# AdaLN + Mamba + MoE kernel in hand-synchronised Bass: moving the zero-fill source and re-laying the expert output buffers in the shared arena, with ordering waits in the scan and the MLP

A Trainium2 kernel in raw Bass, reviewed for correctness before it was run.

## The reference

~~~python
import numpy as np
import jax
import jax.numpy as jnp
def _softmax(x, axis=-1):
    return jax.nn.softmax(x, axis=axis)
def _gelu(x):
    return jax.nn.gelu(x, approximate=True)
def _silu(x):
    return jax.nn.silu(x)
def _sigmoid(x):
    return jax.nn.sigmoid(x)
def _layernorm(x, axis=-1, eps=1e-05):
    m = jnp.mean(x, axis=axis, keepdims=True)
    v = jnp.var(x, axis=axis, keepdims=True)
    return (x - m) / jnp.sqrt(v + eps)
def _scatter_add(tgt, idx, src, axis=0):
    return tgt.at[idx].add(src)
def _segment_sum(src, seg, n):
    return jax.ops.segment_sum(src, seg, n)
kernel_name = 'mk_adaln_d1_jaxref_r8_a74041'
def setup_inputs(seed: int=0):
    np.random.seed(seed)
    _w = jnp.asarray
    def _L0_attn_setup():
        import jax, jax.numpy as jnp
        import numpy as np
        D_MODEL = 128
        D_STATE = 16
        D_CONV = 4
        EXPAND = 2
        D_INNER = EXPAND * D_MODEL
        DT_RANK = D_MODEL // 16
        B, L = (2, 128)
        EPS = 1e-06
        def _rmsnorm(x, w):
            ss = jnp.sum(x * x, axis=-1, keepdims=True)
            return w * x / jnp.sqrt(ss + EPS)
        def _mamba(x, in_proj_w, conv_w, conv_b, x_proj_w, dt_proj_w, dt_proj_b, A_log, Dp, out_proj_w):
            xz = jnp.einsum('bld,ed->ble', x, in_proj_w)
            xm, z = jnp.split(xz, 2, axis=-1)
            xc = jnp.transpose(xm, (0, 2, 1))
            xc = jax.lax.conv_general_dilated(xc, conv_w, window_strides=(1,), padding=[(D_CONV - 1, 0)], feature_group_count=D_INNER)
            xc = xc + conv_b[None, :, None]
            u = jax.nn.silu(jnp.transpose(xc, (0, 2, 1)))
            dbc = jnp.einsum('bld,ed->ble', u, x_proj_w)
            dt = dbc[..., :DT_RANK]
            Bm = dbc[..., DT_RANK:DT_RANK + D_STATE]
            Cm = dbc[..., DT_RANK + D_STATE:]
            delta = jax.nn.softplus(jnp.einsum('blr,dr->bld', dt, dt_proj_w) + dt_proj_b)
            A = -jnp.exp(A_log)
            dA = jnp.exp(delta[..., None] * A)
            dBu = delta[..., None] * Bm[:, :, None, :] * u[..., None]
            def step(h, inp):
                dA_t, dBu_t, C_t = inp
                h = dA_t * h + dBu_t
                y = jnp.einsum('bdn,bn->bd', h, C_t)
                return (h, y)
            h0 = jnp.zeros((x.shape[0], D_INNER, D_STATE), x.dtype)
            _, ys = jax.lax.scan(step, h0, (dA.swapaxes(0, 1), dBu.swapaxes(0, 1), Cm.swapaxes(0, 1)))
            y = ys.swapaxes(0, 1) + u * Dp
            y = y * jax.nn.silu(z)
            return jnp.einsum('ble,de->bld', y, out_proj_w)
        key = jax.random.key(seed)
        ks = jax.random.split(key, 12)
        def rn(k, shape, scale=0.02):
            return jax.random.normal(k, shape, jnp.float32) * scale
        A_log = jnp.log(jnp.broadcast_to(jnp.arange(1, D_STATE + 1, dtype=jnp.float32), (D_INNER, D_STATE)))
        return {'x': jax.random.normal(ks[0], (B, L, D_MODEL), jnp.float32), 'norm1_w': jnp.ones((D_MODEL,), jnp.float32), 'norm2_w': jnp.ones((D_MODEL,), jnp.float32), 'in_proj_w': rn(ks[1], (2 * D_INNER, D_MODEL)), 'conv_w': rn(ks[2], (D_INNER, 1, D_CONV), 0.1), 'conv_b': jnp.zeros((D_INNER,), jnp.float32), 'x_proj_w': rn(ks[3], (DT_RANK + 2 * D_STATE, D_INNER)), 'dt_proj_w': rn(ks[4], (D_INNER, DT_RANK), 0.1), 'dt_proj_b': rn(ks[5], (D_INNER,), 0.1), 'A_log': A_log, 'D': jnp.ones((D_INNER,), jnp.float32), 'out_proj_w': rn(ks[6], (D_MODEL, D_INNER)), 'mlp_w1': rn(ks[7], (4 * D_MODEL, D_MODEL)), 'mlp_b1': jnp.zeros((4 * D_MODEL,), jnp.float32), 'mlp_w2': rn(ks[8], (D_MODEL, 4 * D_MODEL)), 'mlp_b2': jnp.zeros((D_MODEL,), jnp.float32)}
    _L0_attn_in = _L0_attn_setup()
    def _L0_ffn_setup():
        import math
        import jax, jax.numpy as jnp
        import numpy as np
        B, T, D, N, H = (8, 256, 128, 16, 256)
        CAP_FACTOR = 1.25
        key = jax.random.key(seed)
        ks = jax.random.split(key, 4)
        x = jax.random.normal(ks[0], (B, T, D), jnp.float32)
        Wg = jax.random.normal(ks[1], (D, N), jnp.float32) * D ** (-0.5)
        W1 = jax.random.normal(ks[2], (N, D, H), jnp.float32) * D ** (-0.5)
        b1 = jnp.zeros((N, H), jnp.float32)
        W2 = jax.random.normal(ks[3], (N, H, D), jnp.float32) * H ** (-0.5)
        b2 = jnp.zeros((N, D), jnp.float32)
        return {'x': x, 'Wg': Wg, 'W1': W1, 'b1': b1, 'W2': W2, 'b2': b2}
    _L0_ffn_in = _L0_ffn_setup()
    _L0_c = _w((lambda *s: np.random.randn(*s).astype(np.float32) * 0.05)(8, 128))
    _L0_wmod = _w((lambda *s: np.random.randn(*s).astype(np.float32) * 0.05)(128, 6 * 128) * 128 ** (-0.5))
    _d = {'L0_attn_x': _L0_attn_in['x'], 'L0_attn_norm1_w': _L0_attn_in['norm1_w'], 'L0_attn_norm2_w': _L0_attn_in['norm2_w'], 'L0_attn_in_proj_w': _L0_attn_in['in_proj_w'], 'L0_attn_conv_w': _L0_attn_in['conv_w'], 'L0_attn_conv_b': _L0_attn_in['conv_b'], 'L0_attn_x_proj_w': _L0_attn_in['x_proj_w'], 'L0_attn_dt_proj_w': _L0_attn_in['dt_proj_w'], 'L0_attn_dt_proj_b': _L0_attn_in['dt_proj_b'], 'L0_attn_A_log': _L0_attn_in['A_log'], 'L0_attn_D': _L0_attn_in['D'], 'L0_attn_out_proj_w': _L0_attn_in['out_proj_w'], 'L0_attn_mlp_w1': _L0_attn_in['mlp_w1'], 'L0_attn_mlp_b1': _L0_attn_in['mlp_b1'], 'L0_attn_mlp_w2': _L0_attn_in['mlp_w2'], 'L0_attn_mlp_b2': _L0_attn_in['mlp_b2'], 'L0_ffn_Wg': _L0_ffn_in['Wg'], 'L0_ffn_W1': _L0_ffn_in['W1'], 'L0_ffn_b1': _L0_ffn_in['b1'], 'L0_ffn_W2': _L0_ffn_in['W2'], 'L0_ffn_b2': _L0_ffn_in['b2'], 'L0_c': _L0_c, 'L0_wmod': _L0_wmod}
    _x0 = _d['L0_attn_x']
    _d['L0_attn_x'] = jax.random.normal(jax.random.fold_in(jax.random.key(seed), 1), (8, 256, 128), dtype=_x0.dtype)
    del _x0
    return _d
def reference(L0_attn_x, L0_attn_norm1_w, L0_attn_norm2_w, L0_attn_in_proj_w, L0_attn_conv_w, L0_attn_conv_b, L0_attn_x_proj_w, L0_attn_dt_proj_w, L0_attn_dt_proj_b, L0_attn_A_log, L0_attn_D, L0_attn_out_proj_w, L0_attn_mlp_w1, L0_attn_mlp_b1, L0_attn_mlp_w2, L0_attn_mlp_b2, L0_ffn_Wg, L0_ffn_W1, L0_ffn_b1, L0_ffn_W2, L0_ffn_b2, L0_c, L0_wmod):
    def _L0_attn_ref(x, norm1_w, norm2_w, in_proj_w, conv_w, conv_b, x_proj_w, dt_proj_w, dt_proj_b, A_log, D, out_proj_w, mlp_w1, mlp_b1, mlp_w2, mlp_b2):
        import jax, jax.numpy as jnp
        import numpy as np
        D_MODEL = 128
        D_STATE = 16
        D_CONV = 4
        EXPAND = 2
        D_INNER = EXPAND * D_MODEL
        DT_RANK = D_MODEL // 16
        B, L = (2, 128)
        EPS = 1e-06
        def _rmsnorm(x, w):
            ss = jnp.sum(x * x, axis=-1, keepdims=True)
            return w * x / jnp.sqrt(ss + EPS)
        def _mamba(x, in_proj_w, conv_w, conv_b, x_proj_w, dt_proj_w, dt_proj_b, A_log, Dp, out_proj_w):
            xz = jnp.einsum('bld,ed->ble', x, in_proj_w)
            xm, z = jnp.split(xz, 2, axis=-1)
            xc = jnp.transpose(xm, (0, 2, 1))
            xc = jax.lax.conv_general_dilated(xc, conv_w, window_strides=(1,), padding=[(D_CONV - 1, 0)], feature_group_count=D_INNER)
            xc = xc + conv_b[None, :, None]
            u = jax.nn.silu(jnp.transpose(xc, (0, 2, 1)))
            dbc = jnp.einsum('bld,ed->ble', u, x_proj_w)
            dt = dbc[..., :DT_RANK]
            Bm = dbc[..., DT_RANK:DT_RANK + D_STATE]
            Cm = dbc[..., DT_RANK + D_STATE:]
            delta = jax.nn.softplus(jnp.einsum('blr,dr->bld', dt, dt_proj_w) + dt_proj_b)
            A = -jnp.exp(A_log)
            dA = jnp.exp(delta[..., None] * A)
            dBu = delta[..., None] * Bm[:, :, None, :] * u[..., None]
            def step(h, inp):
                dA_t, dBu_t, C_t = inp
                h = dA_t * h + dBu_t
                y = jnp.einsum('bdn,bn->bd', h, C_t)
                return (h, y)
            h0 = jnp.zeros((x.shape[0], D_INNER, D_STATE), x.dtype)
            _, ys = jax.lax.scan(step, h0, (dA.swapaxes(0, 1), dBu.swapaxes(0, 1), Cm.swapaxes(0, 1)))
            y = ys.swapaxes(0, 1) + u * Dp
            y = y * jax.nn.silu(z)
            return jnp.einsum('ble,de->bld', y, out_proj_w)
        h = x + _mamba(_rmsnorm(x, norm1_w), in_proj_w, conv_w, conv_b, x_proj_w, dt_proj_w, dt_proj_b, A_log, D, out_proj_w)
        hn = _rmsnorm(h, norm2_w)
        m = jax.nn.gelu(jnp.einsum('bld,fd->blf', hn, mlp_w1) + mlp_b1, approximate=False)
        m = jnp.einsum('blf,df->bld', m, mlp_w2) + mlp_b2
        return h + m
    def _L0_ffn_ref(x, Wg, W1, b1, W2, b2):
        import math
        import jax, jax.numpy as jnp
        import numpy as np
        B, T, D, N, H = (8, 256, 128, 16, 256)
        CAP_FACTOR = 1.25
        b, t, d = x.shape
        n = Wg.shape[1]
        bt = b * t
        cap = math.ceil(CAP_FACTOR * bt / n)
        logits = jnp.einsum('btd,dn->btn', x, Wg)
        probs = jax.nn.softmax(logits, axis=-1)
        top1_val = probs.max(axis=-1).reshape(bt)
        top1_idx = probs.argmax(axis=-1).reshape(bt)
        x_flat = x.reshape(bt, d)
        masked = jnp.where(top1_idx[None, :] == jnp.arange(n)[:, None], top1_val[None, :], -jnp.inf)
        vals, idx = jax.lax.top_k(masked, cap)
        valid = jnp.isfinite(vals)
        xe = x_flat[idx]
        h = jax.nn.gelu(jnp.einsum('ncd,ndh->nch', xe, W1) + b1[:, None, :])
        out = jnp.einsum('nch,nhd->ncd', h, W2) + b2[:, None, :]
        safe_idx = jnp.where(valid, idx, bt)
        y_flat = x_flat.at[safe_idx.reshape(-1)].set(out.reshape(-1, d), mode='drop')
        return y_flat.reshape(b, t, d)
    x = L0_attn_x
    mod = (_silu(L0_c) @ L0_wmod).reshape(L0_c.shape[0], 6, 1, -1)
    sa, ca, ga, sb, cb, gb = (mod[:, 0], mod[:, 1], mod[:, 2], mod[:, 3], mod[:, 4], mod[:, 5])
    ga = (2 * (ga >= 0) - 1) * jnp.maximum(jnp.abs(ga), 0.25)
    gb = (2 * (gb >= 0) - 1) * jnp.maximum(jnp.abs(gb), 0.25)
    h = _layernorm(x, axis=-1) * (1 + ca) + sa
    x = x + ga * _L0_attn_ref(h, L0_attn_norm1_w, L0_attn_norm2_w, L0_attn_in_proj_w, L0_attn_conv_w, L0_attn_conv_b, L0_attn_x_proj_w, L0_attn_dt_proj_w, L0_attn_dt_proj_b, L0_attn_A_log, L0_attn_D, L0_attn_out_proj_w, L0_attn_mlp_w1, L0_attn_mlp_b1, L0_attn_mlp_w2, L0_attn_mlp_b2)
    h = _layernorm(x, axis=-1) * (1 + cb) + sb
    x = x + gb * _L0_ffn_ref(h, L0_ffn_Wg, L0_ffn_W1, L0_ffn_b1, L0_ffn_W2, L0_ffn_b2)
    return x
_drawn_inputs = setup_inputs
def setup_inputs(seed=0):
    import zlib
    import numpy as np
    out = dict(_drawn_inputs(seed))
    spreads = {'L0_attn_norm1_w': (1.0, 0.6),
     'L0_attn_norm2_w': (1.0, 0.6),
     'L0_attn_conv_b': (0.0, 0.8),
     'L0_attn_D': (1.0, 0.6),
     'L0_attn_mlp_b1': (0.0, 0.499),
     'L0_attn_mlp_b2': (0.0, 0.1),
     'L0_ffn_b1': (0.0, 0.491),
     'L0_ffn_b2': (0.0, 0.329)}
    factors = {'L0_attn_in_proj_w': 8.0,
     'L0_attn_conv_w': 8.0,
     'L0_attn_x_proj_w': 8.0,
     'L0_attn_dt_proj_w': 8.0,
     'L0_attn_dt_proj_b': 8.0,
     'L0_attn_A_log': 8.0,
     'L0_attn_out_proj_w': 8.0,
     'L0_attn_mlp_w1': 8.0,
     'L0_attn_mlp_w2': 3.405}
    for name, (base, spread) in spreads.items():
        noise = np.random.default_rng([zlib.crc32(name.encode()), seed]).standard_normal(out[name].shape)
        drawn = base * np.exp(spread * noise) if base else spread * noise
        out[name] = jnp.asarray(drawn.astype(out[name].dtype))
    for name, factor in factors.items():
        out[name] = (out[name] * factor).astype(out[name].dtype)
    return out
~~~

## The kernel before

This version failed with a data race:

~~~text
RaceCondition: Single-core race (core 0)
WRITE(arena) without proper synchronization with prior op READ(arena) that updates dram_zeroed to 80, but this WRITE only waited on dram_zeroed >= 0. The prior op is SDMA packets on HWDGE queue of SP (qSPDynamicHW) engines 0,1,2,3,4,5,6,7,8,9,10,11,12,13,14,15 (#21 on engine 0).
Prior Instruction I-74 :  SP DMACopy out=[dt.float32@xe_rows_set+6160:[[7700, 128], [1, 1540]]] in=[dt.float32@arena_set+8192:[[15872, 128], [1, 1540]]] queue=qSPDynamicHW mode=Copy oob_is_err=True cce_op=AluOpType.bypass single_packet=False ant_dge_precooked=True  update:S[dram_zeroed]+=16
Current Instruction I-1420 : DVE TensorScalarPtr wait:S[decay_ok]>=1 out=[dt.float32@arena_set+8192:[[15872, 128], [1, 512]]] in=[dt.float32@ps_set+1024:[[4096, 128], [1, 512]], 0, dt.float32@arena_set+6144:[[15872, 128], [1, 512]]] op0=AluOpType.mult reverse0=False op1=AluOpType.add reverse1=False apply_transpose=False is_tensor_scalar_addr=False is_scalar_tensor_tensor=True is_tensor_tensor_scan=True negate_second_output=False  update:S[scanned]++1
~~~

Parts that the change does not touch are left out, as marked.

~~~python
from contextlib import ExitStack
import concourse.bass as bass
from concourse import mybir
F32 = mybir.dt.float32
BF16 = mybir.dt.bfloat16
U32 = mybir.dt.uint32
ALU = mybir.AluOpType
ACT = mybir.ActivationFunctionType
AX_X = mybir.AxisListType.X
P = 128
NB, T = 8, 256
D = 128
DI = 2 * D
NH = DI // P
NS = 16
RANK = D // 16
TAPS = 4
F = 4 * D
FB = F // P
TOK = NB * T
NT = TOK // P
CH = 512
NC = TOK // CH
TC = CH // P
BC = CH // T
NE, H = 16, 256
CAP = -(-5 * TOK // (4 * NE))
SLOTS = NE * CAP
ST = SLOTS // P
G = RANK + 2 * NS
PARTS = 3
W_PAY = 3 * D + 1
SA, CA, GA, SB, CB, GB = range(6)
FAR = 8192.0
STEPS = NS
def adaln_mamba_moe(nc, a, out, xe_dram, dbg):
    with ExitStack() as ctx:
        def sb(name, shape, dt=F32):
            return ctx.enter_context(nc.sbuf_tensor(name, shape, dt))
        def sem(name):
            return ctx.enter_context(nc.semaphore(name))
# ... lines 42 to 54 left out
        c_t = sb("c_t", [D, PARTS * NB])
        w_mod = sb("w_mod", [D, 6 * D])
        consts = sb("consts", [P, 3 * P + 2 * NS + 64])
        ident = consts[:, 0:P]
        earlier = consts[:, P:2 * P]
        token1 = consts[:, 2 * P:2 * P + NT]
        prefer = consts[:, 2 * P + NT:2 * P + NT + NE]
        o_ = 2 * P + NT + NE
        sel_rows = consts[0:PARTS * G, o_:o_ + 2 * NS]
        o_ += 2 * NS
        sel_batch = consts[0:PARTS * NB, o_:o_ + NB]
        o_ += NB
        cut_g = consts[0:PARTS * G, o_:o_ + 2]
        cut_m = consts[0:PARTS * NB, o_ + 2:o_ + 4]
        half = consts[:, o_ + 4:o_ + 4 + TC]
        ones = sb("ones", [1, P])
        id16 = sb("id16", [P, P], BF16)
        sel = sb("sel", [PARTS * G, 2 * NS, P], BF16)
        bsel = sb("bsel", [PARTS * NB, NB, P], BF16)
        neg_a = sb("neg_a", [P, NH, NS])
        silu_c = sb("silu_c", [D, PARTS * NB])
        mod = sb("mod", [PARTS * NB, 6 * D])
        mod_hi = sb("mod_hi", [PARTS * NB, 6 * D], BF16)
        mod_t = sb("mod_t", [PARTS * NB, 6 * D])
        mod_parts = sb("mod_parts", [PARTS * NB, 6 * D], BF16)
        mod_b = sb("mod_b", [P, NB, 5 * D])
        bn = sb("bn", [P, TC, 6])
        mv = sb("mv", [P, TC, 2])
        ss = sb("ss", [P, TC])
        rs = sb("rs", [P, TC])
        h = sb("h", [P, TC, D])
        hn = sb("hn", [P, TC, D])
        h_t = sb("h_t", [D, CH])
        pay = sb("pay", [P, NT, W_PAY])
        base = sb("base", [P, TC, D])
        logits = sb("logits", [P, NT, NE])
        arena = sb("arena", [P, 15872])
        at = [0]
        def take(n):
            at[0] += n
            assert at[0] <= 15872, at[0]
            return arena[:, at[0] - n:at[0]]
        u = take(NH * CH).rearrange("p (h t) -> p h t", h=NH)
        zg = take(NH * CH).rearrange("p (h t) -> p h t", h=NH)
        delta = take(NH * CH).rearrange("p (h t) -> p h t", h=NH)
        du = take(NH * CH).rearrange("p (h t) -> p h t", h=NH)
        soft = take(NH * CH).rearrange("p (h t) -> p h t", h=NH)
        b_rows = take(2 * CH).rearrange("p (k t) -> p k t", k=2)
        drive = take(2 * NH * CH).rearrange("p (k t) -> p k t", k=2)
        state = take(2 * NH * CH).rearrange("p (k t) -> p k t", k=2)
        part = take(2 * NH * CH).rearrange("p (k t) -> p k t", k=2)
        m_t = take(FB * CH).rearrange("p (f t) -> p f t", f=FB)
        at[0] = 0
        xe = take(ST * W_PAY).rearrange("p (s w) -> p s w", w=W_PAY)
        xe_t = take(SLOTS)
        o_t = take(SLOTS)
        fin = take(2 * 4 * D).rearrange("p (k s d) -> p k s d", k=2, s=4)
        g_t = take(2 * 2 * CAP).rearrange("p (k h s) -> p k h s", k=2, h=2)
        dbc_hi = sb("dbc_hi", [PARTS * G, CH], BF16)
        dbc_t = sb("dbc_t", [PARTS * G, CH])
        dbc_parts = sb("dbc_parts", [PARTS * G, CH], BF16)
        dt_rows = sb("dt_rows", [RANK, CH])
        at[0] = 0
        sm = take(NT * NE).rearrange("p (t e) -> p t e", e=NE)
        hot = take(NT * NE).rearrange("p (t e) -> p t e", e=NE)
        msk = take(NT * NE).rearrange("p (t e) -> p t e", e=NE)
        msk_r = take(NT * NE).rearrange("p (t e) -> p t e", e=NE)
        m_parts = take(NT * PARTS * NE // 2).bitcast(BF16).rearrange("p (t k e) -> p t k e", k=PARTS, e=NE)
        h_parts = take(NT * PARTS * NE // 2).bitcast(BF16).rearrange("p (t k e) -> p t k e", k=PARTS, e=NE)
        m_rows = take(TOK // 2)[0:PARTS * NE, :].bitcast(BF16)
        h_rows = take(TOK // 2)[0:PARTS * NE, :].bitcast(BF16)
        junk = take(TOK).bitcast(BF16).rearrange("p (k t) -> p k t", k=2)
        junk2 = take(2 * P).rearrange("p (k t) -> p k t", k=2)
        top = sb("top", [P, NT])
        first = sb("first", [P, NT])
        cnt = sb("cnt", [P, NT, 3])
        slot_f = sb("slot_f", [P, NT, 4])
        slot = sb("slot", [P, NT], U32)
        tok_f = sb("tok_f", [P, ST, 2])
        tok = sb("tok", [P, ST], U32)
        zeros = state.rearrange("p k t -> p (k t)")[:, 0:4 * W_PAY]
        ps = ctx.enter_context(nc.psum_tensor("ps", [P, 8, CH], F32))
        bank_b, bank_c = ps[:, 0, :], ps[:, 1, :]
        decay = ps[:, 2:4, :]
        ysum = ps[:, 4:6, :]
        side = [ps[:, 6, :], ps[:, 7, :]]
        block = ctx.enter_context(nc.Block())
        S = {n: sem(n) for n in (
            "ld_mod", "ld_const", "ld_w", "ld_m", "ld_e", "dram_zeroed", "base_out", "rows_out", "xe_in", "rg_in", "final_out",
            "silu_c_ok", "mod_mm", "mod_raw", "mod_hi_ok", "mod_parts_ok", "mod_bc", "mod_bc_copied", "mod_bc_copied_v",
            "gate_rows", "sel_ok", "decay_zeroed", "neg_a_ok",
            "ln_var", "ln_rstd", "rms_ss", "rms_rs", "hn_ok", "hn_tr", "h_t_ok",
            "xm_mm", "conv0", "conv_ok", "u_ok", "z_mm", "z_ok", "dbc_mm", "dbc_copied", "dbc_r1", "dbc_mid", "dbc_ok",
            "dt_ok", "dp_mm", "dp_abs", "dp_max", "dp_ln", "delta_ok", "du_ok",
            "b_bcast", "b_copied", "drive_ok", "decay_ok", "scanned", "c_bcast", "weighted", "summed",
            "y_read", "yg_ok", "op_mm", "h2_ok", "rms2_ss", "rms2_rs", "hn2_ok", "hn2_tr", "h2_t_ok", "f1_mm", "gelu_ok",
            "f2_mm", "f2_read", "ln2_var", "ln2_rstd", "hm_ok", "hm_tr", "hm_t_ok", "lg_mm", "lg_ok", "base_ok", "x1_ok",
            "e_exp", "e_d", "parts_ok", "hid_ok", "rt_tr", "rt_rows", "row_mm", "ranked", "slot_ok", "zero_ok",
            "xt_tr", "xt_ok", "e1_mm", "e1_ok", "e2_mm", "e2_ok", "o_tr", "fin_ok", "tok_ok",
            "dve_step", "act_step", "pool_step")}
        S["ld_x"] = [sem(f"ld_x{c}") for c in range(NC)]
        def chunk(c):
            return slice(TC * c, TC * (c + 1))
        @block.sync
        def _(sp):
            sp.dma_start(c_t[:], a["c_t"]).then_inc(S["ld_mod"], 16)
            sp.dma_start(w_mod[:], a["w_mod"]).then_inc(S["ld_mod"], 16)
            sp.dma_start(consts[:], a["consts"]).then_inc(S["ld_const"], 16)
            for c in range(NC):
                sp.dma_start(x[:, chunk(c), :], a["x"][:, chunk(c), :]).then_inc(S["ld_x"][c], 16)
                if c == 0:
                    sp.dma_start(cols[:], a["cols"]).then_inc(S["ld_w"], 16)
                    sp.dma_start(chan[:], a["chan"]).then_inc(S["ld_w"], 16)
                    sp.dma_start(w_in[:], a["w_in"]).then_inc(S["ld_w"], 16)
                    sp.dma_start(w_xp[:], a["w_xp"]).then_inc(S["ld_w"], 16)
                    sp.dma_start(w_dt[:], a["w_dt"]).then_inc(S["ld_w"], 16)
            sp.dma_start(w_out[:], a["w_out"]).then_inc(S["ld_m"], 16)
# ... lines 172 to 176 left out
            rows = xe_dram.rearrange("(p s) w -> p (s w)", p=P)
            for s in range(0, ST, 4):
                sp.dma_start(rows[:, s * W_PAY:(s + 4) * W_PAY], zeros).then_inc(S["dram_zeroed"], 16)
            sp.dma_start(w_e1[:], a["w_e1"]).then_inc(S["ld_e"], 16)
            sp.dma_start(w_e2[:], a["w_e2"]).then_inc(S["ld_e"], 16)
# ... lines 182 to 186 left out
            xv = xe_dram.rearrange("(s p) w -> p s w", p=P)
            for s in range(0, ST, 4):
                sp.dma_start(xe[:, s:s + 4, :], xv[:, s:s + 4, :]).then_inc(S["xe_in"], 16)
            sp.wait_ge(S["base_out"], 16 * NC)
            sp.wait_ge(S["final_out"], 16 * ST)
        @block.gpsimd
        def _(gp):
# ... lines 194 to 197 left out
            def settle():
                gp.wait_ge(S["pool_step"], n_step[0])
            nc.gpsimd.memset(zeros, 0.0).then_inc(S["zero_ok"], 1)
            nc.gpsimd.memset(ones[:], 1.0).then_inc(S["sel_ok"], 1)
            gp.wait_ge(S["ld_const"], 16)
            step(nc.gpsimd.tensor_copy(pay[:, :, 3 * D], token1))
            def inverse_root(src, eps, done, ready, c, count=1):
                gp.wait_ge(ready, c + 1)
                step(nc.gpsimd.tensor_scalar(rs[:], src, eps, None, ALU.add))
                settle()
                nc.gpsimd.tensor_tensor(rs[:], rs[:], half, ALU.pow).then_inc(done, 1)
            def front(c):
                inverse_root(mv[:, :, 1], 1e-5, S["ln_rstd"], S["ln_var"], c)
# ... lines 211 to 218 left out
            def drive_step(k, n, buf):
                gp.wait_ge(S["b_copied"], k + n + 1)
                if not (isinstance(n, int) and k + n < 2):
                    gp.wait_ge(S["scanned"], 2 * (k + n - 1))
                nc.gpsimd.tensor_tensor(
# ... lines 224 to 244 left out
                nc.gpsimd.tensor_tensor(base[:], base[:], t[:, :, D:2 * D], ALU.add).then_inc(S["base_ok"], 1)
            for c in range(NC):
                front(c)
                scan(c)
                back(c)
            gp.wait_ge(S["dram_zeroed"], 16 * (ST // 4))
            for t in range(NT):
                gp.wait_ge(S["ranked"], t + 1)
                s = slot_f[:, t, :]
                step(nc.gpsimd.tensor_tensor(s[:, 0:1], cnt[:, t, 0:1], cnt[:, t, 1:2], ALU.add))
                settle()
                step(nc.gpsimd.tensor_tensor(s[:, 1:2], s[:, 0:1], cnt[:, t, 2:3], ALU.add))
                settle()
                step(nc.gpsimd.tensor_scalar(s[:, 2:3], s[:, 1:2], float(CAP), FAR, ALU.is_ge, ALU.mult))
                step(nc.gpsimd.tensor_tensor(s[:, 3:4], s[:, 1:2], first[:, t:t + 1], ALU.add))
                settle()
                nc.gpsimd.tensor_tensor(slot_f[:, t, 0:1], s[:, 2:3], s[:, 3:4], ALU.add).then_inc(S["slot_ok"], 1)
                gp.wait_ge(S["slot_ok"], 2 * t + 1)
                nc.gpsimd.tensor_copy(slot[:, t:t + 1], slot_f[:, t, 0:1]).then_inc(S["slot_ok"], 1)
                gp.wait_ge(S["slot_ok"], 2 * t + 2)
                nc.gpsimd.indirect_dma_start(
                    xe_dram, bass.IndirectOffsetOnAxis(ap=slot[:, t:t + 1], axis=0), pay[:, t, :], None,
                    bounds_check=SLOTS - 1, oob_is_err=False).then_inc(S["rows_out"], 16)
            gp.wait_ge(S["xe_in"], 16 * (ST // 4))
            step(nc.gpsimd.tensor_scalar(tok_f[:, :, 0], xe[:, :, 3 * D], 0.0, FAR, ALU.is_equal, ALU.mult))
            step(nc.gpsimd.tensor_scalar(tok_f[:, :, 1], xe[:, :, 3 * D], -1.0, None, ALU.add))
            settle()
            step(nc.gpsimd.tensor_tensor(tok_f[:, :, 0], tok_f[:, :, 0], tok_f[:, :, 1], ALU.add))
            settle()
            step(nc.gpsimd.tensor_copy(tok[:], tok_f[:, :, 0]))
            settle()
            gp.wait_ge(S["base_out"], 16 * NC)
            flat = out.rearrange("b t d -> (b t) d")
            for s in range(ST):
                gp.wait_ge(S["fin_ok"], s // 4 + 1)
                nc.gpsimd.indirect_dma_start(
                    flat, bass.IndirectOffsetOnAxis(ap=tok[:, s:s + 1], axis=0), fin[:, s // 4 % 2, s % 4, :], None,
                    bounds_check=TOK - 1, oob_is_err=False).then_inc(S["final_out"], 16)
        @block.scalar
        def _(act):
            act.wait_ge(S["ld_mod"], 32)
            nc.scalar.activation(silu_c[:], c_t[:], ACT.Silu).then_inc(S["silu_c_ok"], 1)
            act.wait_ge(S["mod_mm"], 2)
            nc.scalar.activation(mod[:, 0:CH], side[0][0:PARTS * NB, :], ACT.Copy).then_inc(S["mod_raw"], 1)
            nc.scalar.activation(mod[:, CH:6 * D], side[1][0:PARTS * NB, 0:6 * D - CH], ACT.Copy).then_inc(S["mod_raw"], 1)
            act.wait_ge(S["ld_w"], 16 * 5)
            nc.scalar.activation(neg_a[:], chan[:, :, TAPS + 3:], ACT.Exp).then_inc(S["act_step"], 1)
            for b in range(0, NB, 1):
                act.wait_ge(S["mod_bc"], 2 * b + 2)
                nc.scalar.activation(mod_b[:, b, 0:CH], side[0], ACT.Copy).then_inc(S["mod_bc_copied"], 1)
                nc.scalar.activation(mod_b[:, b, CH:5 * D], side[1][:, 0:D], ACT.Copy).then_inc(S["mod_bc_copied"], 1)
            def front(c):
                act.wait_ge(S["hn_tr"], c + 1)
                nc.scalar.activation(h_t[:], side[0], ACT.Copy, scale=cols[:, 0:1]).then_inc(S["h_t_ok"], 1)
                for j in range(NH):
                    act.wait_ge(S["xm_mm"], NH * c + j + 1)
                    nc.scalar.activation(u[:, j, :], side[1 - j], ACT.Identity, bias=chan[:, j, TAPS:TAPS + 1],
                                         scale=chan[:, j, TAPS - 1:TAPS]).then_inc(S["conv0"], 1)
                for j in range(NH):
                    act.wait_ge(S["conv_ok"], NH * c + j + 1)
                    nc.scalar.activation(u[:, j, :], u[:, j, :], ACT.Silu).then_inc(S["u_ok"], 1)
                for j in range(NH):
                    act.wait_ge(S["z_mm"], NH * c + j + 1)
                    nc.scalar.activation(zg[:, j, :], side[1 - j], ACT.Silu).then_inc(S["z_ok"], 1)
                act.wait_ge(S["dbc_mm"], c + 1)
                nc.scalar.activation(dbc_hi[:], side[1][0:PARTS * G, :], ACT.Copy).then_inc(S["dbc_copied"], 1)
                nc.scalar.activation(dt_rows[:], side[1][0:RANK, :], ACT.Copy).then_inc(S["dt_ok"], 1)
                act.wait_ge(S["dbc_r1"], c + 1)
                nc.scalar.activation(dbc_hi[:], dbc_t[:], ACT.Copy).then_inc(S["dbc_mid"], 1)
                for j in range(NH):
                    act.wait_ge(S["dp_mm"], NH * c + j + 1)
                    act.wait_ge(S["dp_max"], NH * c + j + 1)
                    nc.scalar.activation(soft[:, j, :], side[j], ACT.Abs, bias=chan[:, j, TAPS + 1:TAPS + 2]
                                         ).then_inc(S["dp_abs"], 1)
                act.wait_ge(S["dp_abs"], NH * (c + 1))
                nc.scalar.activation(soft, soft, ACT.Exp, scale=-1.0).then_inc(S["act_step"], 1)
                act.wait_ge(S["act_step"], c + 2)
                nc.scalar.activation(soft, soft, ACT.Ln, bias=1.0).then_inc(S["dp_ln"], 2)
            def copy_b(k, n, buf):
                act.wait_ge(S["b_bcast"], k + n + 1)
                if not (isinstance(n, int) and k + n < 2):
                    act.wait_ge(S["drive_ok"], k + n - 1)
                nc.scalar.activation(b_rows[:, buf, :], bank_b, ACT.Copy).then_inc(S["b_copied"], 1)
            def decay_step(k, n):
                for j in range(NH):
                    if not (isinstance(n, int) and k + n < 1):
                        act.wait_ge(S["scanned"], 2 * (k + n - 1) + j + 1)
                    nc.scalar.activation(decay[:, j, :].rearrange("p (b t) -> p b t", b=BC)[:, :, 1:T],
                                         delta[:, j, :].rearrange("p (b t) -> p b t", b=BC)[:, :, 1:T], ACT.Exp,
                                         scale=neg_a[:, j, bass.ds(n, 1)]).then_inc(S["decay_ok"], 1)
            def scan(c):
                k = STEPS * c
                if c == 0:
                    act.wait_ge(S["neg_a_ok"], 1)
                    act.wait_ge(S["decay_zeroed"], 1)
                act.wait_ge(S["delta_ok"], c + 1)
                copy_b(k, 0, 0)
                copy_b(k, 1, 1)
                decay_step(k, 0)
                copy_b(k, 2, 0)
                decay_step(k, 1)
                copy_b(k, 3, 1)
                with act.Fori(1, STEPS // 2 - 1) as i:
                    decay_step(k, i * 2)
                    copy_b(k, i * 2 + 2, 0)
                    decay_step(k, i * 2 + 1)
                    copy_b(k, i * 2 + 3, 1)
                decay_step(k, STEPS - 2)
                decay_step(k, STEPS - 1)
            def back(c):
                act.wait_ge(S["hn2_tr"], c + 1)
                nc.scalar.activation(h_t[:], side[1], ACT.Copy, scale=cols[:, 1:2]).then_inc(S["h2_t_ok"], 1)
                for f in range(FB):
                    act.wait_ge(S["f1_mm"], FB * c + f + 1)
                    nc.scalar.activation(m_t[:, f, :], side[f % 2], ACT.Gelu, bias=cols[:, 2 + f:3 + f]
                                         ).then_inc(S["gelu_ok"], 1)
                act.wait_ge(S["hm_tr"], c + 1)
                nc.scalar.activation(h_t[:], side[1], ACT.Copy).then_inc(S["hm_t_ok"], 1)
            for c in range(NC):
                front(c)
                scan(c)
                back(c)
            act.wait_ge(S["e_d"], 1)
            nc.scalar.activation(msk, sm, ACT.Exp).then_inc(S["e_exp"], 1)
            act.wait_ge(S["rt_tr"], 2 * NT)
            nc.scalar.activation(h_rows, ps[0:PARTS * NE, 2:4, :].bitcast(BF16), ACT.Copy).then_inc(S["rt_rows"], 1)
            for e in range(NE):
                act.wait_ge(S["e1_mm"], e + 1)
                if e >= 2:
                    act.wait_ge(S["e2_mm"], e - 1)
                for j in range(2):
                    nc.scalar.activation(g_t[:, e % 2, j, :], ps[:, 2 + e % 2, j * CAP:(j + 1) * CAP], ACT.Gelu_apprx_tanh,
                                         bias=cols[:, 2 + FB + 2 * e + j:3 + FB + 2 * e + j]).then_inc(S["e1_ok"], 1)
        @block.vector
        def _(dve):
            n_step = [0]
            def step(ins):
                n_step[0] += 1
                ins.then_inc(S["dve_step"], 1)
            def settle():
                dve.wait_ge(S["dve_step"], n_step[0])
            v = nc.vector
            step(v.memset(decay.rearrange("p h (b t) -> p (h b) t", t=T)[:, :, 0:1], 0.0))
            dve.wait_ge(S["ld_const"], 16)
            step(v.tensor_copy(id16[:], ident))
            step(v.tensor_copy(bsel[:], sel_batch.unsqueeze(2).to_broadcast([PARTS * NB, NB, P])))
            v.tensor_copy(sel[:], sel_rows.unsqueeze(2).to_broadcast([PARTS * G, 2 * NS, P])).then_inc(S["decay_zeroed"], 1)
            dve.wait_ge(S["mod_raw"], 2)
            m6 = mod[:].rearrange("p (k s d) -> p k s d", k=2, s=3)
            t6 = mod_t[:].rearrange("p (k s d) -> p k s d", k=2, s=3)
            step(v.tensor_scalar(m6[:, :, 1, :], m6[:, :, 1, :], 1.0, None, ALU.add))
            step(v.tensor_scalar(t6[:, :, 0, :], m6[:, :, 2, :], 0.0, 2.0, ALU.is_ge, ALU.mult))
            step(v.scalar_tensor_tensor(t6[:, :, 1, :], m6[:, :, 2, :], -1.0, m6[:, :, 2, :], ALU.mult, ALU.max))
            settle()
            step(v.tensor_scalar(t6[:, :, 1, :], t6[:, :, 1, :], 0.25, None, ALU.max))
            settle()
            step(v.scalar_tensor_tensor(m6[:, :, 2, :], t6[:, :, 0, :], -1.0, t6[:, :, 1, :], ALU.add, ALU.mult))
# ... lines 402 to 410 left out
            dve.wait_ge(S["act_step"], 1)
            v.tensor_scalar(neg_a[:], neg_a[:], -1.0, None, ALU.mult).then_inc(S["neg_a_ok"], 1)
            for b in range(NB):
                dve.wait_ge(S["mod_bc_copied"], 2 * b + 2)
# ... lines 415 to 421 left out
            def norm(src, var_ready, rstd_ready, c, dst):
# ... lines 423 to 435 left out
                settle()
            def rms(c, ss_ready, rs_ready, done):
                for t in range(TC):
                    ins = v.scalar_tensor_tensor(hn[:, t, :], h[:, t, :], 1.0, h[:, t, :], ALU.mult, ALU.mult,
# ... lines 440 to 444 left out
                for t in range(TC):
                    ins = v.tensor_scalar(hn[:, t, :], h[:, t, :], rs[:, t:t + 1], None, ALU.mult)
                    if t < TC - 1:
                        step(ins)
                ins.then_inc(done, 1)
            def front(c):
                dve.wait_ge(S["ld_x"][c], 16)
                norm(x[:, chunk(c), :], S["ln_var"], S["ln_rstd"], c, h[:])
                dve.wait_ge(S["mod_bc_copied"], 2 * NB)
                step(v.tensor_tensor(by_batch(h[:]), by_batch(h[:]), rows_of(c, CA), ALU.mult))
                settle()
                step(v.tensor_tensor(by_batch(h[:]), by_batch(h[:]), rows_of(c, SA), ALU.add))
                settle()
                if c:
                    dve.wait_ge(S["hn2_tr"], c)
                rms(c, S["rms_ss"], S["rms_rs"], S["hn_ok"])
                for j in range(NH):
                    dve.wait_ge(S["conv0"], NH * c + j + 1)
                    xm = side[1 - j].rearrange("p (b t) -> p b t", b=BC)
                    acc = u[:, j, :].rearrange("p (b t) -> p b t", b=BC)
                    for s in range(1, TAPS):
                        ins = v.scalar_tensor_tensor(acc[:, :, s:T], xm[:, :, 0:T - s],
                                                     chan[:, j, TAPS - 1 - s:TAPS - s], acc[:, :, s:T], ALU.mult, ALU.add)
                        if s < TAPS - 1:
                            step(ins)
                            settle()
                    ins.then_inc(S["conv_ok"], 1)
                dve.wait_ge(S["dbc_copied"], c + 1)
                dve.wait_ge(S["dt_ok"], c + 1)
                v.scalar_tensor_tensor(dbc_t[:], dbc_hi[:], cut_g[:, 0:1], side[1][0:PARTS * G, :], ALU.mult, ALU.add
                                       ).then_inc(S["dbc_r1"], 1)
                dve.wait_ge(S["dbc_mid"], c + 1)
                v.scalar_tensor_tensor(dbc_parts[:], dbc_hi[:], cut_g[:, 1:2], dbc_t[:], ALU.mult, ALU.add
                                       ).then_inc(S["dbc_ok"], 1)
                for j in range(NH):
                    dve.wait_ge(S["dp_mm"], NH * c + j + 1)
                    v.tensor_scalar(delta[:, j, :], side[j], chan[:, j, TAPS + 1:TAPS + 2], 0.0, ALU.add, ALU.max
                                    ).then_inc(S["dp_max"], 1)
            def scan_step(k, n, buf):
                dve.wait_ge(S["drive_ok"], k + n + 1)
                for j in range(NH):
                    dve.wait_ge(S["decay_ok"], 2 * (k + n) + j + 1)
                    v.tensor_tensor_scan(state[:, buf, j * CH:(j + 1) * CH], decay[:, j, :],
                                         drive[:, buf, j * CH:(j + 1) * CH], 0.0, ALU.mult, ALU.add
                                         ).then_inc(S["scanned"], 1)
            def weight_step(k, n, buf):
                dve.wait_ge(S["c_bcast"], k + n + 1)
                dve.wait_ge(S["scanned"], 2 * (k + n) + 2)
                if not (isinstance(n, int) and k + n < 2):
                    dve.wait_ge(S["summed"], k + n - 1)
                v.tensor_tensor(part[:, buf, :].rearrange("p (h t) -> p h t", h=NH),
                                state[:, buf, :].rearrange("p (h t) -> p h t", h=NH),
                                bank_c.unsqueeze(1).to_broadcast([P, NH, CH]), ALU.mult).then_inc(S["weighted"], 1)
            def scan(c):
                k = STEPS * c
                scan_step(k, 0, 0)
                scan_step(k, 1, 1)
                weight_step(k, 0, 0)
                with dve.Fori(1, STEPS // 2) as i:
                    scan_step(k, i * 2, 0)
                    weight_step(k, i * 2 - 1, 1)
                    scan_step(k, i * 2 + 1, 1)
                    weight_step(k, i * 2, 0)
                weight_step(k, STEPS - 1, 1)
            def back(c):
                dve.wait_ge(S["summed"], STEPS * (c + 1))
                dve.wait_ge(S["z_ok"], NH * (c + 1))
                for j in range(NH):
                    ins = v.scalar_tensor_tensor(u[:, j, :], u[:, j, :], chan[:, j, TAPS + 2:TAPS + 3], ysum[:, j, :],
                                                 ALU.mult, ALU.add)
                    if j < NH - 1:
                        step(ins)
                ins.then_inc(S["y_read"], 1)
                dve.wait_ge(S["op_mm"], c + 1)
                v.tensor_tensor(h[:], side[0].rearrange("p (t d) -> p t d", d=D), h[:], ALU.add).then_inc(S["h2_ok"], 1)
                dve.wait_ge(S["h2_ok"], c + 1)
                dve.wait_ge(S["hn_tr"], c + 1)
# ... lines 522 to 548 left out
            dve.wait_ge(S["e_d"], 1)
            step(v.tensor_scalar(hot, sm, 0.0, None, ALU.is_equal))
            settle()
            step(v.tensor_tensor(hot, hot, prefer.unsqueeze(1).to_broadcast([P, NT, NE]), ALU.mult))
# ... lines 553 to 568 left out
                step(v.tensor_copy(h_parts[:, :, k, :], hot))
                step(v.tensor_copy(m_parts[:, :, k, :], msk))
                settle()
                if k < PARTS - 1:
                    step(v.tensor_tensor(msk, msk, m_parts[:, :, k, :], ALU.subtract))
                    settle()
            v.memset(junk2[:, 0, 0:1], 0.0).then_inc(S["parts_ok"], 1)
            dve.wait_ge(S["rt_tr"], 2 * NT)
            v.tensor_copy(m_rows, ps[0:PARTS * NE, 0:2, :].bitcast(BF16)).then_inc(S["hid_ok"], 1)
            for t in range(NT):
                dve.wait_ge(S["row_mm"], t + 1)
                row = ps[:, 4 * (t % 2):4 * (t % 2) + 4, :].rearrange("p b t -> p (b t)")
                mine = top[:, t:t + 1]
                if t >= 2:
                    dve.wait_ge(S["ranked"], t - 1)
                if t:
                    step(v.tensor_scalar(junk[:, t % 2, 0:t * P], row[:, 0:t * P], mine, None, ALU.is_ge, ALU.add,
                                         accum_out=cnt[:, t, 0:1]))
                else:
                    step(v.memset(cnt[:, 0, 0:1], 0.0))
                step(v.tensor_scalar(junk[:, t % 2, t * P:TOK], row[:, t * P:TOK], mine, None, ALU.is_gt, ALU.add,
                                     accum_out=cnt[:, t, 1:2]))
                v.scalar_tensor_tensor(junk2[:, t % 2, :], row[:, t * P:(t + 1) * P], mine, earlier, ALU.is_equal, ALU.mult,
                                       accum_out=cnt[:, t, 2:3]).then_inc(S["ranked"], 1)
            for s in range(0, ST, 4):
                g = s // 4
                dve.wait_ge(S["xt_tr"], g + 1)
                v.tensor_copy(xe_t[:, s * P:(s + 4) * P], ps[:, g % 2, :]).then_inc(S["xt_ok"], 1)
            done = 0
            for e in range(NE):
                dve.wait_ge(S["e2_mm"], e + 1)
                v.tensor_scalar(o_t[:, e * CAP:(e + 1) * CAP], ps[:, 4 + e % 2, 0:CAP],
                                cols[:, 2 + FB + 2 * NE + e:3 + FB + 2 * NE + e], None, ALU.add).then_inc(S["e2_ok"], 1)
                while (done + 4) * P <= (e + 1) * CAP:
                    g = done // 4
                    dve.wait_ge(S["o_tr"], g + 1)
                    if g >= 2:
                        dve.wait_ge(S["final_out"], 16 * 4 * (g - 1))
                    f = fin[:, g % 2, :, :]
                    step(v.tensor_tensor(f, ps[:, 6 + g % 2, :].rearrange("p (s d) -> p s d", d=D),
                                         xe[:, done:done + 4, 2 * D:3 * D], ALU.mult))
                    settle()
                    v.tensor_tensor(f, f, xe[:, done:done + 4, D:2 * D], ALU.add).then_inc(S["fin_ok"], 1)
                    done += 4
        @block.tensor
        def _(pe):
            mm = nc.tensor.matmul
            pe.wait_ge(S["silu_c_ok"], 1)
            mm(side[0][0:PARTS * NB, :], silu_c[:], w_mod[:, 0:CH], start=True, stop=True).then_inc(S["mod_mm"], 1)
            mm(side[1][0:PARTS * NB, 0:6 * D - CH], silu_c[:], w_mod[:, CH:6 * D], start=True, stop=True
               ).then_inc(S["mod_mm"], 1)
            pe.wait_ge(S["mod_parts_ok"], 1)
            for b in range(NB):
                if b:
                    pe.wait_ge(S["mod_bc_copied"], 2 * b)
                    pe.wait_ge(S["gate_rows"], b)
                mm(side[0], bsel[:, b, :], mod_parts[:, 0:CH], start=True, stop=True).then_inc(S["mod_bc"], 1)
                mm(side[1][:, 0:6 * D - CH], bsel[:, b, :], mod_parts[:, CH:6 * D], start=True, stop=True
                   ).then_inc(S["mod_bc"], 1)
            def to_channels(bank, src, done):
                for t in range(TC):
                    ins = nc.tensor.transpose(bank[:, t * P:(t + 1) * P], src[:, t, :], ident)
                ins.then_inc(done, 1)
            def front(c):
                pe.wait_ge(S["hn_ok"], c + 1)
                if c:
                    pe.wait_ge(S["lg_ok"], c)
                else:
                    pe.wait_ge(S["gate_rows"], NB)
                    pe.wait_ge(S["mod_bc_copied"], 2 * NB)
                to_channels(side[0], hn, S["hn_tr"])
                pe.wait_ge(S["h_t_ok"], c + 1)
                pe.wait_ge(S["ld_w"], 16 * 5)
                for j in range(NH):
                    mm(side[1 - j], w_in[:, j * P:(j + 1) * P], h_t[:], start=True, stop=True).then_inc(S["xm_mm"], 1)
# ... lines 644 to 657 left out
            def bcast_b(k, n):
                if not (isinstance(n, int) and k + n < 1):
                    pe.wait_ge(S["b_copied"], k + n)
                mm(bank_b, sel[:, bass.ds(n, 1), :].rearrange("p o c -> p (o c)"), dbc_parts[:], start=True, stop=True
                   ).then_inc(S["b_bcast"], 1)
            def bcast_c(k, n):
                if not (isinstance(n, int) and k + n < 1):
                    pe.wait_ge(S["weighted"], k + n)
                mm(bank_c, sel[:, bass.ds(n + NS, 1), :].rearrange("p o c -> p (o c)"), dbc_parts[:], start=True, stop=True
                   ).then_inc(S["c_bcast"], 1)
            def sum_step(k, n, buf, start, stop):
                pe.wait_ge(S["weighted"], k + n + 1)
                for j in range(NH):
                    ins = mm(ysum[:, j, :], ident, part[:, buf, j * CH:(j + 1) * CH], start=start, stop=stop,
# ... lines 672 to 694 left out
            def back(c):
# ... lines 696 to 712 left out
                for t in range(TC):
                    mm(side[0][:, t * D:(t + 1) * D], ones[:], b2row[:], start=True, stop=False)
                    for f in range(FB):
                        ins = mm(side[0][:, t * D:(t + 1) * D], m_t[:, f, t * P:(t + 1) * P], w_m2[:, f, :],
                                 start=False, stop=(f == FB - 1))
                ins.then_inc(S["f2_mm"], 1)
# ... lines 719 to 745 left out
            pe.wait_ge(S["ranked"], NT)
            pe.wait_ge(S["xe_in"], 16 * (ST // 4))
            for g in range(ST // 4):
                if g >= 2:
                    pe.wait_ge(S["xt_ok"], g - 1)
# ... lines 751 to 778 left out
            for e in range(NE):
# ... lines 780 to 782 left out
                while (g + 1) * CH <= e * CAP:
                    to_slots(g)
                    g += 1
            while g < SLOTS // CH:
                to_slots(g)
                g += 1
def kernel(**inputs):
# ... lines 790 to 798 left out
    f = np.float32
    consts = np.zeros((P, 3 * P + 2 * NS + 64), f)
    consts[:, 0:P] = np.eye(P)
    consts[:, P:2 * P] = np.tril(np.ones((P, P)), -1)
    consts[:, 2 * P:2 * P + NT] = np.arange(P)[:, None] + P * np.arange(NT)[None, :] + 1
    consts[:, 2 * P + NT:2 * P + NT + NE] = NE - np.arange(NE)[None, :]
    o = 2 * P + NT + NE
    for k in range(PARTS):
# ... lines 807 to 816 left out
    x_proj = arr("attn_x_proj_w").T
    chan = np.concatenate([arr("attn_conv_w")[:, 0, :], arr("attn_conv_b")[:, None], arr("attn_dt_proj_b")[:, None],
                           arr("attn_D")[:, None], arr("attn_A_log")], 1)
    cols = np.concatenate([arr("attn_norm1_w")[:, None], arr("attn_norm2_w")[:, None],
                           arr("attn_mlp_b1").reshape(FB, P).T, arr("ffn_b1").reshape(NE * 2, P).T,
                           arr("ffn_b2").T], 1)
    arrays = {
# ... lines 824 to 834 left out
        "w_m2": by_part(arr("attn_mlp_w2").T, FB),
        "b2row": lay(arr("attn_mlp_b2")[None, :]),
        "w_g": lay(arr("ffn_Wg")),
        "w_e1": lay(arr("ffn_W1").transpose(1, 0, 2)),
# ... lines 839 to 841 left out
    a = {n: nc.dram_tensor("in_" + n, v.shape, F32, kind="ExternalInput").ap() for n, v in arrays.items()}
    out = nc.dram_tensor("out_0", (NB, T, D), F32, kind="ExternalOutput").ap()
    xe_dram = nc.dram_tensor("xe_rows", (SLOTS, W_PAY), F32, kind="Internal").ap()
    adaln_mamba_moe(nc, a, out, xe_dram, None)
    r = run(nc, [{"in_" + n: v for n, v in arrays.items()}], core_ids=[0])
    return r.results[0]["out_0"]
~~~

## The change

The zero block that clears the DRAM slot table moves from the scan's `state` region to the MLP's `m_t` region, and the first Gelu that writes `m_t` waits for the zeroing DMAs. Each scan step also waits until the weighting that last read its `state` buffer has finished. The expert result `fin` gets one place for every slot tile instead of two rotating ones, so the vector engine needs no wait on scatter DMAs in flight. The arena grows to 16384 columns to hold it.

~~~diff
--- before.py
+++ after.py
@@ -87,13 +87,13 @@
         h_t = sb("h_t", [D, CH])
         pay = sb("pay", [P, NT, W_PAY])
         base = sb("base", [P, TC, D])
         logits = sb("logits", [P, NT, NE])
-        arena = sb("arena", [P, 15872])
+        arena = sb("arena", [P, 16384])
         at = [0]
         def take(n):
             at[0] += n
-            assert at[0] <= 15872, at[0]
+            assert at[0] <= 16384, at[0]
             return arena[:, at[0] - n:at[0]]
         u = take(NH * CH).rearrange("p (h t) -> p h t", h=NH)
         zg = take(NH * CH).rearrange("p (h t) -> p h t", h=NH)
         delta = take(NH * CH).rearrange("p (h t) -> p h t", h=NH)
@@ -107,9 +107,9 @@
         at[0] = 0
         xe = take(ST * W_PAY).rearrange("p (s w) -> p s w", w=W_PAY)
         xe_t = take(SLOTS)
         o_t = take(SLOTS)
-        fin = take(2 * 4 * D).rearrange("p (k s d) -> p k s d", k=2, s=4)
+        fin = take(SLOTS).rearrange("p (s d) -> p s d", d=D)
         g_t = take(2 * 2 * CAP).rearrange("p (k h s) -> p k h s", k=2, h=2)
         dbc_hi = sb("dbc_hi", [PARTS * G, CH], BF16)
         dbc_t = sb("dbc_t", [PARTS * G, CH])
         dbc_parts = sb("dbc_parts", [PARTS * G, CH], BF16)
@@ -131,9 +131,9 @@
         slot_f = sb("slot_f", [P, NT, 4])
         slot = sb("slot", [P, NT], U32)
         tok_f = sb("tok_f", [P, ST, 2])
         tok = sb("tok", [P, ST], U32)
-        zeros = state.rearrange("p k t -> p (k t)")[:, 0:4 * W_PAY]
+        zeros = m_t.rearrange("p f t -> p (f t)")[:, 0:4 * W_PAY]
         ps = ctx.enter_context(nc.psum_tensor("ps", [P, 8, CH], F32))
         bank_b, bank_c = ps[:, 0, :], ps[:, 1, :]
         decay = ps[:, 2:4, :]
         ysum = ps[:, 4:6, :]
@@ -277,9 +277,9 @@
             flat = out.rearrange("b t d -> (b t) d")
             for s in range(ST):
                 gp.wait_ge(S["fin_ok"], s // 4 + 1)
                 nc.gpsimd.indirect_dma_start(
-                    flat, bass.IndirectOffsetOnAxis(ap=tok[:, s:s + 1], axis=0), fin[:, s // 4 % 2, s % 4, :], None,
+                    flat, bass.IndirectOffsetOnAxis(ap=tok[:, s:s + 1], axis=0), fin[:, s, :], None,
                     bounds_check=TOK - 1, oob_is_err=False).then_inc(S["final_out"], 16)
         @block.scalar
         def _(act):
             act.wait_ge(S["ld_mod"], 32)
@@ -353,8 +353,10 @@
                 decay_step(k, STEPS - 1)
             def back(c):
                 act.wait_ge(S["hn2_tr"], c + 1)
                 nc.scalar.activation(h_t[:], side[1], ACT.Copy, scale=cols[:, 1:2]).then_inc(S["h2_t_ok"], 1)
+                if c == 0:
+                    act.wait_ge(S["dram_zeroed"], 16 * (ST // 4))
                 for f in range(FB):
                     act.wait_ge(S["f1_mm"], FB * c + f + 1)
                     nc.scalar.activation(m_t[:, f, :], side[f % 2], ACT.Gelu, bias=cols[:, 2 + f:3 + f]
                                          ).then_inc(S["gelu_ok"], 1)
@@ -481,8 +483,10 @@
                     v.tensor_scalar(delta[:, j, :], side[j], chan[:, j, TAPS + 1:TAPS + 2], 0.0, ALU.add, ALU.max
                                     ).then_inc(S["dp_max"], 1)
             def scan_step(k, n, buf):
                 dve.wait_ge(S["drive_ok"], k + n + 1)
+                if not (isinstance(n, int) and k + n < 2):
+                    dve.wait_ge(S["weighted"], k + n - 1)
                 for j in range(NH):
                     dve.wait_ge(S["decay_ok"], 2 * (k + n) + j + 1)
                     v.tensor_tensor_scan(state[:, buf, j * CH:(j + 1) * CH], decay[:, j, :],
                                          drive[:, buf, j * CH:(j + 1) * CH], 0.0, ALU.mult, ALU.add
@@ -601,11 +605,9 @@
                                 cols[:, 2 + FB + 2 * NE + e:3 + FB + 2 * NE + e], None, ALU.add).then_inc(S["e2_ok"], 1)
                 while (done + 4) * P <= (e + 1) * CAP:
                     g = done // 4
                     dve.wait_ge(S["o_tr"], g + 1)
-                    if g >= 2:
-                        dve.wait_ge(S["final_out"], 16 * 4 * (g - 1))
-                    f = fin[:, g % 2, :, :]
+                    f = fin[:, done:done + 4, :]
                     step(v.tensor_tensor(f, ps[:, 6 + g % 2, :].rearrange("p (s d) -> p s d", d=D),
                                          xe[:, done:done + 4, 2 * D:3 * D], ALU.mult))
                     settle()
                     v.tensor_tensor(f, f, xe[:, done:done + 4, D:2 * D], ALU.add).then_inc(S["fin_ok"], 1)
~~~

## The check

The check is the build for the chip, then a run in the instruction-level simulator with its race detector on. The run must end, and the outputs must be finite and agree with the reference within bounds. The ways it can end:

A. it passes
B. a data race: two accesses to the same memory (SBUF, PSUM or DRAM) that nothing orders, a PSUM bank conflict among them
C. a semaphore race: a wait that different increments can meet, or an increment or clear that is not ordered with a wait and can change what the wait sees
D. deadlock or hang: instructions wait on each other for ever, whether the build finds the cycle, the simulator stops, or the run times out
E. NaN or inf turns up in an output or on the way
F. wrong values: finite, but they differ from the reference by more than the check allows
G. a read of memory that was never written or still holds another tile's data, or an access out of bounds
H. the build refuses the kernel: no space, an operand or instruction that the hardware rules do not allow, or a check of the builder such as low-precision accumulation
I. the chip stops the program with an error

## The review, before the run

**Arena layout.** The Mamba overlay is `state` 8192–10240, `part` 10240–12288 and `m_t` 12288–14336. `zeros` takes 4·385 = 1540 columns, so it sits at 12288–13828, inside `m_t` and past `part`. In the expert overlay `xe` ends at 7700, `xe_t` at 10260 and `o_t` at 12820. `fin` (2560) ends at 15380 and `g_t` (640) at 16020, under 16384. The routing overlay ends at 6144.

**SBUF space.** The arena is now 64 KiB per partition. Adding the visible tensors and plausible shapes for the hidden weights gives about 204,000 bytes. The Trainium skill's SBUF page puts the usable space near 208 KiB (212,992), so it fits.

**The reported race.** GpSimd memsets `zeros`, SP's five DMAs read it, and the first later writer is ACT's Gelu in `back(0)`. ACT now executes `act.wait_ge(S["dram_zeroed"], 16 * (ST // 4))` = 80, which is all five DMAs. `part` ends where `zeros` begins, so nothing writes there earlier. SP issues those DMAs before it handles any `base` output, so the wait closes no cycle. Later DVE writes of `o_t` and `fin` over this region follow through `gelu_ok`, PE and `f2_mm`.

**State reuse.** Step n overwrites the buffer that `weight_step` n-2 read. That step raises `weighted` to k+n-1, exactly the new wait. In DVE order weight n-2 precedes scan n: scan 0, scan 1, weight 0, then scan 2, weight 1 and so on. It cannot block itself. At c = 1, n = 0 the wait is 15 of 16 already given.

**Other scan buffers.**
- `drive`: `scanned >= 2(k+n-1)` means step n-2 has been read.
- `b_rows`: `drive_ok >= k+n-1`.
- `part`: `summed >= k+n-1`.
- Decay banks: ACT rewrites bank 2+j only after `scanned` for the same j of step n-1.
- Banks 0 and 1: PE waits for `b_copied` and `weighted`.

These hold across chunks: k=16, n=0 for `drive` needs 30, the end of step 14.

**`fin`.** Before, DVE waited for part of `final_out` while later scatters could add to it. The Trainium skill's DMA page warns that DMAs sharing a semaphore can meet a partial count early. Now each of the 20 slot tiles is written once. `done` runs 0, 4, 8, 12, 16; `fin_ok` reaches 5; GpSimd reads `fin[:, s, :]` after `s // 4 + 1`. SP's final wait is the full 320. The visible waits on shared DMA semaphores (`ld_mod`, `ld_w`, `dram_zeroed`, `base_out`, `xe_in`, `final_out`) ask for totals.

**Expert pipeline deadlock.** DVE blocks on `o_tr` after giving `e2_ok` e+1. PE's next expert can proceed on that count and reach `to_slots`. Removing the `final_out` wait takes away an edge and adds none.

**Overlay changes.** `xe` loads should follow `rows_out`, which follows all of `ranked` and hence PE's reads of the row tables. `g_t` overlaps nothing now, and `e2_mm >= e-1` guards its two buffers.

**Same-engine reuse elsewhere.** `junk` waits for `ranked`, the in-place `fin` add follows `settle()`, and `soft` waits for `dp_abs` and `act_step`.

**Numerics.** Softplus, tap order, gate floor, exact against tanh Gelu, and the three-part bf16 split match the reference. Empty slots give token 8191, beyond TOK-1, and are dropped. A near tie in routing could flip a token, but that is unlikely.

**Least trust.** The previous run stopped at the first scan step, so it says nothing about `back`, chunks 1–3, routing or the experts under the detector. Several of their waits lie in omitted lines (SP 182–186, PE 751–782). The unordered scatters into `xe_dram` and `out` are safe only because their rows are distinct and the detector sees real addresses.

A 63%, B 16%, C 4%, D 3%, E 1%, F 7%, G 2%, H 3%, I 1%

Forecast: A

## The result

The version passed the check.

## Why

The earlier run settles the first point. Its writer waits for `S[decay_ok]>=1`. Since `scan_step` waits for `2 * (k + n) + j + 1`, that is chunk 0, step 0, half 0. It writes columns 8192 to 8703 of the arena, the start of `state`. The prior reader is the DMA to `xe_rows_set+6160`, and 6160 = 16·385, so it is the last of the five zeroing copies. The detector says the write "only waited on dram_zeroed >= 0".

**Zero source.** `zeros` now covers columns 12288 to 13827, inside `m_t`. In the Mamba overlay the only printed write to that region after the memset of `zeros` is the Gelu's. The Gelu loop follows `act.wait_ge(S["dram_zeroed"], 16 * (ST // 4))`, which is 80, the full count of five copies. The wait stands before the loop, and that matters because the 1540 columns touch all four `f` blocks, the last by four columns. Waiting for 64 would have been a slip. The Trainium skill's DMA page says increments of copies in flight can fill such a count before an earlier copy has landed. Asking at chunk 0 alone is enough, since the count never falls and ACT runs in order.

**`state` reuse.** Step n writes the buffer that `weight_step` n-2 read. The new line `dve.wait_ge(S["weighted"], k + n - 1)` asks for exactly that. The DVE order is scan 0, scan 1, weight 0, scan 2, weight 1. So scan 2 needs 1, given by weight 0. At chunk 1, steps 0 and 1 need 15 and 16, and both were given in chunk 0. With `k + n`, scan 2 would need 2, but weight 1 stands behind it on the same engine, and DVE would wait on itself for ever.

**`fin`.** `done` takes 0, 4, 8, 12 and 16, at experts 3, 6, 9, 12 and 15, so each of the 20 places is written for one group only. The two DVE passes over a group are separated by `settle()`. GpSimd reads after `gp.wait_ge(S["fin_ok"], s // 4 + 1)`, at most 5. The removed wait asked for 64, 128 and 192 of a count that later scatters could also raise. It is no longer needed, because no place is written again. Keeping `fin[:, g % 2, :, :]` while dropping the wait would have let group 2 overwrite rows whose scatter might still be reading.

**Space.** The expert overlay ends at 7700 + 2560 + 2560 + 2560 + 640 = 16020. The old bound of 15872 would have failed the `take` assertion, so the larger arena is required. The build accepted 16384 columns.

**What is not settled.** The three edits arrived together, and no run leaves one out. The earlier run shows only that the old `zeros` was a race. Whether the detector would have objected to `state` reuse resting on DVE program order alone was not run. Whether it would have objected to the partial `final_out` wait was not run either, because that version stopped at the first scan. SP's waits around the zeroing, the `xe` loads and PE's `to_slots` stand in lines left out. The pass shows that they suffice in this run, but their reasons cannot be read here.

## On a chip

The Trainium skill's ScalarE page measures activation-table error on trn2, up to 165 ULP for exp on inputs in [1,2). Nothing shown says whether the simulator reproduces those tables, so a near tie in routing or in the capacity ranking could fall differently on a chip. No run on a chip is shown.

## The review in hindsight

The forecast was right. The step that decided it was placing `zeros` at 12288–13828, finding that the Gelu is the first later writer, and matching the new wait to 80, the total of five DMAs. The second was checking the `weighted` wait against the DVE issue order, which closed both the overwrite and the self-block.

The review also noticed that the removed `final_out` wait asked for a partial count, so that one place per slot tile removes a hazard and not only a stall.

One sentence named no ground: "SP issues those DMAs before it handles any `base` output, so the wait closes no cycle." SP's wait for `base_ok` stands in lines left out, but the race report supports the sentence. The last zeroing copy, I-74, is the prior op of the first scan write, so SP had issued all five copies by then, and by the order of the stages `base` was not yet ready. The change does not touch SP. The review's own reservation was fair: the earlier run had reached no further than the first scan step, so everything behind it was untested by that run.

## What to carry to other kernels

When a scratch region is moved within a shared arena, list every later writer of its new columns and make the first of them wait for the full count of the DMAs still reading it, and check that the other writers are ordered behind that wait. For a two-buffer loop, write out the issue order of the engine that waits: a count one too low can free the buffer early, and one too high can make the engine wait for its own later instruction. Where a buffer is reused on a partial count of a shared DMA semaphore, giving each transfer its own place, not written again while a transfer may still read it, removes the need for that wait.
